# A change to a kernel

A Trainium2 kernel in raw Bass. Each change is traced through the code before it is run; then its result is given, and at the end why.

## The inputs

From the reference program:

~~~python
kernel_name = 'mk_decoder_preln_d4_seqx_r8_66ca7a'
~~~

The reference program's inputs, by name, type and shape:

~~~text
x: float32 [1, 1024, 128]
ctx_1024: float32 [1, 6404, 128]
mask_SxS_bc0: bool [1024, 1024]
mask_BxSxS2_if1: int32 [1, 1024, 6404]
mask_BxS2_bk0: bool [1, 6404]
mask_BxS2_if0: int32 [1, 6404]
L0_attn_Wq: float32 [128, 128]
L0_attn_Wk: float32 [32, 128]
L0_attn_Wv: float32 [32, 128]
L0_attn_Wp: float32 [128, 128]
L0_attn_q_gain: float32 [16]
L0_xattn_Wq: float32 [128, 128]
L0_xattn_Wk: float32 [128, 128]
L0_xattn_Wv: float32 [128, 128]
L0_xattn_hist_W: float32 [128, 256]
L0_xattn_hist_b: float32 [256]
L0_xattn_hist_ln_g: float32 [256]
L0_xattn_hist_ln_b: float32 [256]
L0_xattn_ctx_W1: float32 [256, 64]
L0_xattn_ctx_b1: float32 [64]
L0_xattn_ctx_W2: float32 [64, 1]
L0_xattn_ctx_b2: float32 [1]
L0_xattn_kg_W1: float32 [256, 128]
L0_xattn_kg_b1: float32 [128]
L0_xattn_kg_ln_g: float32 [128]
L0_xattn_kg_ln_b: float32 [128]
L0_xattn_kg_W2: float32 [128, 144]
L0_xattn_kg_b2: float32 [144]
L0_xattn_proj_W: float32 [128, 128]
L0_xattn_proj_b: float32 [128]
L0_ffn_Wg: float32 [128, 8]
L0_ffn_W1: float32 [8, 128, 256]
L0_ffn_W2: float32 [8, 256, 128]
L1_attn_time_decay: float32 [128]
L1_attn_time_first: float32 [128]
L1_attn_time_mix_k: float32 [1, 1, 128]
L1_attn_time_mix_v: float32 [1, 1, 128]
L1_attn_time_mix_r: float32 [1, 1, 128]
L1_attn_W_key: float32 [128, 128]
L1_attn_W_value: float32 [128, 128]
L1_attn_W_receptance: float32 [128, 128]
L1_attn_W_output: float32 [128, 128]
L1_xattn_Wq: float32 [128, 128]
L1_xattn_Wk: float32 [128, 128]
L1_xattn_Wv: float32 [128, 128]
L1_xattn_Wo: float32 [128, 128]
L1_xattn_bo: float32 [128]
L1_ffn_W1: float32 [128, 512]
L1_ffn_b1: float32 [512]
L1_ffn_W2: float32 [512, 128]
L1_ffn_b2: float32 [128]
L2_attn_w_qkv: float32 [384, 128]
L2_attn_w_out: float32 [128, 128]
L2_attn_b_out: float32 [128]
L2_attn_proj: float32 [8, 16, 128]
L2_xattn_q_w: float32 [128, 128]
L2_xattn_q_b: float32 [128]
L2_xattn_kv_w: float32 [128, 256]
L2_xattn_kv_b: float32 [256]
L2_xattn_proj_w: float32 [128, 128]
L2_xattn_proj_b: float32 [128]
L2_ffn_gate_w: bfloat16 [32, 128]
L2_ffn_bias: float32 [32]
L2_ffn_W1: bfloat16 [32, 128, 64]
L2_ffn_W3: bfloat16 [32, 128, 64]
L2_ffn_W2: bfloat16 [32, 64, 128]
L2_ffn_sw1: bfloat16 [64, 128]
L2_ffn_sw3: bfloat16 [64, 128]
L2_ffn_sw2: bfloat16 [128, 64]
L3_attn_Wq: float32 [4, 128, 128]
L3_attn_Wk: float32 [4, 128, 128]
L3_attn_Wv: float32 [4, 128, 128]
L3_attn_Wg: float32 [4, 128, 128]
L3_attn_Wo: float32 [4, 128, 128]
L3_attn_W1: float32 [4, 128, 256]
L3_attn_W2: float32 [4, 256, 128]
L3_attn_ln_scale: float32 [128]
L3_attn_ln_bias: float32 [128]
L3_attn_gn_scale: float32 [4, 128]
L3_attn_gn_bias: float32 [4, 128]
L3_xattn_Wk: float32 [128, 128]
L3_xattn_bk: float32 [128]
L3_xattn_Wv: float32 [128, 128]
L3_xattn_bv: float32 [128]
L3_xattn_Wq: float32 [128, 128]
L3_xattn_bq: float32 [128]
L3_xattn_Woff: float32 [80, 128]
L3_xattn_boff: float32 [80]
L3_xattn_Wo: float32 [128, 128]
L3_xattn_bo: float32 [128]
L3_ffn_W1: float32 [8, 128, 512]
L3_ffn_b1: float32 [8, 512]
L3_ffn_W2: float32 [8, 512, 128]
L3_ffn_b2: float32 [8, 128]
~~~

## The kernel

This version passes the check below. Parts that the changes do not touch are left out, as marked.

~~~python
from contextlib import ExitStack
import concourse.bass as bass
from concourse import mybir
P = 128
T = 1024
NT = T // P
D = 128
H = 16
HD = D // H
S = 6404
KT = (S + P - 1) // P
SP = KT * P
BANK = 512
# ... lines 14 to 16 left out
AX = mybir.AxisListType
# ... lines 18 to 28 left out
    def step(self, ins):
        ins.then_inc(self.sem, 1)
        self.n += 1
        self.eng.wait_ge(self.sem, self.base + self.n)
# ... lines 33 to 42 left out
    def sb(self, name, shape, dt=F32):
        return self.ctx.enter_context(self.nc.sbuf_tensor(self.unique(name), shape, dt))
# ... lines 45 to 58 left out
def bc(ap, shape):
    while ap.ndim < len(shape):
        ap = ap.unsqueeze(ap.ndim)
    return ap.to_broadcast(list(shape))
def mid(ap, n):
    return ap.unsqueeze(1).to_broadcast([ap.shape[0], n, ap.shape[1]])
# ... lines 65 to 68 left out
    def sb(self, name, shape, dt=F32):
        return self.ctx.enter_context(self.nc.sbuf_tensor(name, shape, dt))
# ... lines 71 to 76 left out
    nc, dr = k.nc, k.dram
# ... lines 78 to 88 left out
        kept = s.sem("kept")
# ... lines 90 to 139 left out
        both = s.sb("both", [P, NT, 2])
# ... lines 141 to 206 left out
def project(k, srcT, tiles, w, n, dst, bias=None, act=None):
# ... lines 208 to 211 left out
        product = s.sem("product")
        kept = s.sem("kept")
# ... lines 214 to 237 left out
        kept = s.sem("kept")
# ... lines 239 to 250 left out
def project_add(k, srcT, w, bias=None):
    nc = k.nc
    with Stage(nc) as s:
        product = s.sem("product")
# ... lines 255 to 273 left out
def experts(k, E, F, w1, w2, func, gate=None, b1=None, b2=None):
    nc = k.nc
    FC = F // P
    with Stage(nc) as s:
        hid = s.sb("hid", [P, 2, FC, T])
        up = s.sem("up")
        hid_ready = s.sem("hid_ready")
        down = s.sem("down")
# ... lines 282 to 336 left out
def relu_ffn(k):
    dr = k.dram
    F = 512
    FC = F // P
# ... lines 341 to 355 left out
def choice_ffn(k):
    nc, dr = k.nc, k.dram
    E, F = 8, 256
    FC = F // P
# ... lines 360 to 370 left out
            red = g.sb("red", [P, NT])
# ... lines 372 to 437 left out
    nc, dr = k.nc, k.dram
# ... lines 439 to 443 left out
    nc, dr = k.nc, k.dram
# ... lines 445 to 467 left out
        product = s.sem("product")
# ... lines 469 to 534 left out
def linear_attention(k):
    nc, dr = k.nc, k.dram
    HH, HW = 8, 16
    with Stage(nc) as s:
        wrows = s.sb("wrows", [HW, 2 * HH, D])
        proj = s.sb("proj", [HW, HH, D])
# ... lines 541 to 550 left out
            product = g.sem("product")
            kept = g.sem("kept")
# ... lines 553 to 577 left out
            prod = g.sb("prod", [P, NT, P])
# ... lines 579 to 584 left out
            scores = g.sem("scores")
# ... lines 586 to 605 left out
                def weigh(h):
                    pe.wait_ge(prod_ready, h + 1)
                    if h >= 1:
                        pe.wait_ge(done, h)
                    for t in range(NT):
                        last = nc.tensor.matmul(k.ps[:, 6, t * 32:t * 32 + HW + 1], prod[:, t, :], v1[:, t, h, :],
                                                start=True, stop=True)
                    last.then_inc(sums, 1)
# ... lines 614 to 677 left out
def routed_ffn(k):
    nc, dr = k.nc, k.dram
    E, F, TOP = 32, 64, 4
# ... lines 681 to 689 left out
            raw = g.sb("raw", [P, 3, E * F], BF16)
            before = g.sb("before", [P, P])
            bias = g.sb("bias", [P, E])
# ... lines 693 to 697 left out
            scores = g.sb("scores", [P, NT, E])
# ... lines 699 to 704 left out
            red = g.sb("red", [P, NT])
# ... lines 706 to 771 left out
            hid = g.sb("hid", [P, 2, T])
# ... lines 773 to 776 left out
            silu = g.sem("silu")
            product = g.sem("product")
# ... lines 779 to 847 left out
PARTS = 6
ONE = PARTS * HD
SHIFT = ONE + 1
ROWS = SHIFT + 3
SLOT = 64
# ... lines 853 to 863 left out
        rows = g.sb("rows", [P, KT, D])
# ... lines 865 to 867 left out
        kept = g.sem("kept")
# ... lines 869 to 1005 left out
    nc, dr = k.nc, k.dram
# ... lines 1007 to 1032 left out
HALVES = 2 * PAIRS
# ... lines 1034 to 1067 left out
    half = pieces()
# ... lines 1069 to 1146 left out
                def slot(i):
                    return qstack[:, par, :, :, i * HD:(i + 1) * HD]
# ... lines 1149 to 1215 left out
            def weigh(e):
                _, h, i = e
                p = h // 2
                ts = range(2 * i, min(2 * i + 2, KT))
                if i == 0:
                    pe.wait_ge(values_loaded[p % 2], 16 * (p // 2 + 1))
                    if h:
                        pe.wait_ge(sums_taken, h)
                pe.wait_ge(probs_ready, 2 * (h * KT + ts[-1]) + 2)
                for t in ts:
                    for a in range(2):
                        at = 32 * (2 * a + t % 2)
                        last = nc.tensor.matmul(k.ps[at:at + HD + 1, 3, :], vstack[:, p % 2, a, t, :],
                                                probs[:, (h * KT + t) % slots, a, :],
                                                start=(t < 2), stop=(t >= KT - 2), skip_group_check=True)
                last.then_inc(weighed, 1)
# ... lines 1232 to 1335 left out
def masked_attention(k):
    nc, dr = k.nc, k.dram
    with Stage(nc) as s:
# ... lines 1339 to 1346 left out
        with Stage(nc) as g:
            raw = g.sb("raw", [P, 3, S], I32)
# ... lines 1349 to 1355 left out
            kept = g.sem("kept")
# ... lines 1357 to 1423 left out
def cross_attention(k):
    nc, dr = k.nc, k.dram
    with Stage(nc) as s:
# ... lines 1427 to 1430 left out
        wo = s.sb("wo", [P, D])
        bias = s.sb("bias", [P, 3, D])
# ... lines 1433 to 1453 left out
def causal_programme(lag):
# ... lines 1455 to 1457 left out
    for h in range(HALVES):
        mine = chunks_of(h + 2) if h + 2 < HALVES else []
        if h % 2 == 0 and h + 2 < HALVES:
            p = (h + 2) // 2
            mine = ([("keys", p // 2)] if p % 2 == 0 else []) + [("queries", p)] + mine
# ... lines 1463 to 1482 left out
def causal_attend(k, q, keys, values, later, out):
# ... lines 1484 to 1495 left out
    with Stage(nc) as s:
# ... lines 1497 to 1544 left out
        def _(pool):
# ... lines 1546 to 1556 left out
            half = PARTS * HD
# ... lines 1558 to 1563 left out
        def _(pe):
# ... lines 1565 to 1569 left out
            def piece(e):
# ... lines 1571 to 1580 left out
                for a in range(2):
                    rows = slice(a * SLOT, a * SLOT + SHIFT)
                    last = nc.tensor.matmul(ring(e)[:, a * BANK:a * BANK + n], qturned[rows, p, t * P:(t + 1) * P],
                                            kturned[rows, p // 2, c * BANK:c * BANK + n], start=True, stop=not at_end,
                                            skip_group_check=True)
                if at_end:
                    for a in range(2):
                        last = nc.tensor.matmul(ring(e)[:, a * BANK + n - P:a * BANK + n], k.lower[:], hidden[:], start=False, stop=True,
                                                skip_group_check=True)
                last.then_inc(ring_filled, 1)
            def score(e):
# ... lines 1592 to 1600 left out
                rows = slice(a * SLOT, a * SLOT + ROWS)
                last = nc.tensor.matmul(k.ps[:, v % 3, q0:], kturned[rows, p // 2, t * P:(t + 1) * P],
                                        qturned[rows, p, b * BANK + q0:(b + 1) * BANK], start=True, stop=not masked,
                                        skip_group_check=True)
# ... lines 1605 to 1611 left out
            def weigh(e):
                _, h, i = e
                p, b = divmod(h, 2)
                n = tiles_of(b)
                if i == 0 and h:
                    pe.wait_ge(sums_taken, h)
                pe.wait_ge(probs_ready, 2 * unit_at[h, 2 * i + 1] + 2)
                for t in (2 * i, 2 * i + 1):
                    q0 = first_column(b, t)
                    for a in range(2):
                        at = 32 * (2 * a + t % 2)
                        last = nc.tensor.matmul(k.ps[at:at + HD + 1, 3, q0:], vstack[:, p // 2, t, :],
                                                probs[:, unit_at[h, t] % slots, a, q0:],
                                                start=(t < 2), stop=(t >= n - 2), skip_group_check=True)
                last.then_inc(weighed, 1)
# ... lines 1627 to 1689 left out
                elif e[0] == "weigh" and e[2] == tiles_of(e[1] % 2) // 2 - 1:
# ... lines 1691 to 1696 left out
        def _(dve):
# ... lines 1698 to 1722 left out
            def finish(e):
# ... lines 1724 to 1727 left out
                acc = ring(e)[:, 0:P].rearrange("p (m r) -> p m r", m=4)[:, :, 0:2 * (HD + 1)].rearrange("p m (a r) -> p m a r", a=2)
# ... lines 1729 to 1755 left out
def quantise(k, src, dstT, scale):
    nc = k.nc
    with Stage(nc) as s:
# ... lines 1759 to 1763 left out
        kept = s.sem("kept")
# ... lines 1765 to 1784 left out
def ternary_attention(k):
    nc, dr = k.nc, k.dram
# ... lines 1787 to 1790 left out
    with Stage(nc) as s:
        wT = s.sb("wT", [P, N + D], BF16)
        alpha = s.sb("alpha", [P, 4])
        scale = s.sb("scale", [P, NT])
# ... lines 1795 to 1802 left out
        with Stage(nc) as g:
            rows = g.sb("rows", [P, 4, D])
# ... lines 1805 to 1813 left out
            kept = g.sem("kept")
# ... lines 1815 to 1849 left out
        with Stage(nc) as g:
# ... lines 1851 to 1857 left out
            product = g.sem("product")
# ... lines 1859 to 1872 left out
            def _(dve):
                o = InOrder(dve, order)
                dve.wait_ge(product, 1)
                acc = k.ps[:, 0:4, :].rearrange("p b (j n) -> p (b j) n", j=2)
# ... lines 1877 to 1891 left out
                for src, heads, at, fac in ((q[:], H, 0, var[:, :, 0:H]), (kk, KVH, D, var[:, :, H:H + KVH])):
                    src4 = src.rearrange("p t (h d) -> p t h d", d=HD)
                    dst4 = turn1[:, :, at:at + heads * HD].rearrange("p t (h d) -> p t h d", d=HD)
                    half = HD // 2
# ... lines 1896 to 1910 left out
        with Stage(nc) as g:
            order = g.sem("order")
            product = g.sem("product")
# ... lines 1914 to 1921 left out
            def _(dve):
                o = InOrder(dve, order)
                dve.wait_ge(product, 1)
                acc = k.ps[:, 0:2, :].rearrange("p b (j n) -> p (b j) n", j=4)
# ... lines 1926 to 1928 left out
def context_kernels(k, kern, beside):
    nc, dr = k.nc, k.dram
    C, F = 2 * D, 64
    n = "L0_xattn_"
    with Stage(nc) as s:
        hist_w = s.sb("hist_w", [P, C])
        rows = s.sb("rows", [P, 3, C])
# ... lines 1936 to 1953 left out
        red = s.sb("red", [P, KT])
        with Stage(nc) as g:
# ... lines 1956 to 1961 left out
            product = g.sem("product")
# ... lines 1963 to 2008 left out
        with Stage(nc) as g:
            ehT = g.sb("ehT", [P, 2, SP])
            hid = g.sb("hid", [F, 2, BANK])
            scaled = g.sem("scaled")
# ... lines 2013 to 2017 left out
            up = g.sem("up")
            hid_ready = g.sem("hid_ready")
            down = g.sem("down")
# ... lines 2021 to 2100 left out
        with Stage(nc) as g:
            top = g.sb("top", [P, 4])
            lane = g.sb("lane", [1, 2])
            acc = g.sb("acc", [P, 1])
# ... lines 2105 to 2111 left out
            red = g.sb("red", [1, H])
# ... lines 2113 to 2119 left out
            def _(dve):
# ... lines 2121 to 2148 left out
                by_head = ker[:].rearrange("p (h j) -> p h j", h=H)
# ... lines 2150 to 2192 left out
WINDOW = 4 * ROWS_OUT
# ... lines 2194 to 2197 left out
def convolved_attention(k):
    nc, dr = k.nc, k.dram
    n = "L0_xattn_"
    with Stage(nc) as s:
# ... lines 2202 to 2217 left out
        with Stage(nc) as g:
# ... lines 2219 to 2222 left out
            product = g.sem("product")
            kept = g.sem("kept")
# ... lines 2225 to 2238 left out
            def _(dve):
                o = InOrder(dve, order)
                for i, (src, parts) in enumerate(((qT, qparts), (kT, kparts))):
                    dve.wait_ge(product, i + 1)
                    made = k.ps[:, 2 * i:2 * i + 2, :].rearrange("p a b -> p (a b)")
# ... lines 2244 to 2260 left out
                dve.wait_ge(product, 3)
                for b in range(2):
                    nc.vector.tensor_copy(v[:, 4 * b:4 * b + 4, :, 0:HD],
                                          k.ps[:, 4 + b, :].rearrange("p (t h d) -> p t h d", t=4, h=H)).then_inc(kept, 1)
# ... lines 2265 to 2270 left out
        def load_stacks(sp):
            for i, (stack, wide, use) in enumerate(((qstack, QW, (0, 1, 2, 0, 1, 0)), (kstack, T, (0, 0, 0, 1, 1, 2)))):
                sp.wait_ge(stored[i], 16)
                for slot, part in enumerate(use):
                    for odd in range(2):
                        first = 64 * odd + slot * HD
                        sp.dma_start(stack[first:first + HD],
                                     k.parts_dram[i, part, :, 0:wide].rearrange("(h o d) t -> o d h t", o=2, d=HD)[odd]).then_inc(loaded, 16)
# ... lines 2279 to 2281 left out
        with Stage(nc) as g:
            turned = g.sem("turned")
            kept = g.sem("kept")
# ... lines 2285 to 2291 left out
            def _(dve):
                dve.wait_ge(turned, 1)
                for i in range(WINDOWS):
                    rows = min(WINDOW, T - i * WINDOW)
# ... lines 2296 to 2298 left out
                    nc.vector.tensor_copy(dst, src[:, 0:full, 0:ROWS_OUT]).then_inc(kept, 1)
                    if rest:
                        nc.vector.tensor_copy(outT[:, i * WINDOW + full * ROWS_OUT:T], src[:, full, 0:rest]).then_inc(kept, 1)
        project_add(k, outT, w[:, 3, :], proj_b[:])
def planes(k, qstack, kstack, v, kern, shifts, out, loaded):
# ... lines 2304 to 2307 left out
    with Stage(nc) as s:
# ... lines 2309 to 2315 left out
        bias = s.sb("bias", [P, 2, 2, 4])
# ... lines 2317 to 2323 left out
        scores = s.sem("scores")
# ... lines 2325 to 2365 left out
        def score_at(pe, u, i):
            win, g = divmod(u, 4)
            pair, b = divmod(i, 2)
# ... lines 2369 to 2375 left out
            last.then_inc(scores, 1)
        @block.tensor
        def _(pe):
# ... lines 2379 to 2406 left out
            def weigh(u, ts):
                pe.wait_ge(turned_kept, 2 * kept_before[u + 1] - (1 if 0 in ts else 0))
                if 0 in ts:
                    pe.wait_ge(cleared, 4)
                    if u:
                        pe.wait_ge(done, u)
                for t in ts:
                    for j in range(4):
                        last = nc.tensor.matmul(k.ps[32 * j:32 * j + HD + 1, 7, 0:P], v[:, t, 4 * (u % 4) + j, :],
                                                powerT[:, u % 2, t, j].rearrange("p i r -> p (i r)"),
                                                start=(t == 0), stop=(t == NT - 1), skip_group_check=True)
                if NT - 1 in ts:
                    last.then_inc(weighed, 1)
# ... lines 2420 to 2469 left out
        def _(act):
            def raise_to(u, i, b):
# ... lines 2472 to 2475 left out
                nc.scalar.activation(part, part, ACT.Exp, bias=bias[:, u % 2, 1, i:i + 1], scale=1.0 / TINY).then_inc(powers, 1)
# ... lines 2477 to 2484 left out
            def keep_share(u):
# ... lines 2486 to 2488 left out
                nc.scalar.copy(share[:], k.ps[:, 7, 0:P]).then_inc(share_kept, 1)
# ... lines 2490 to 2512 left out
        def _(dve):
            o = InOrder(dve, order)
            def keep_some(u, i):
                win = u // 4
                pair, b = divmod(i, 2)
                if u % 4 == 0 and i == 0:
                    dve.wait_ge(masks_loaded[win % 2], masks_in(win))
                dve.wait_ge(scores, 4 * u + i + 1)
# ... lines 2521 to 2534 left out
            def place_top(u):
# ... lines 2536 to 2538 left out
                nc.vector.tensor_scalar(bias[:, u % 2, 1, 0:n], bias[:, u % 2, 0, 0:n], 1.0 / TINY, None, ALU.mult).then_inc(top_ready, 1)
            def finish(u):
                win, g = divmod(u, 4)
                dve.wait_ge(share_turned, u + 1)
                acc = k.ps[:, 7, 2 * P:3 * P].rearrange("p (j r) -> p j r", j=4)
# ... lines 2544 to 2546 left out
                nc.vector.tensor_tensor(out[:, win, 32 * g:32 * g + 32].rearrange("p (j d) -> p j d", d=HD), acc[:, :, 0:HD],
                                        bc(inverse[:], [P, 4, HD]), ALU.mult).then_inc(done, 1)
# ... lines 2549 to 2587 left out
CHUNK = 4
CHUNKS_OF_T = NT // CHUNK
LAYERS, RH, RW, RF = 4, 8, 16, 256
# ... lines 2591 to 2593 left out
LINE = 4 * HD
def last_steps():
    return [("chain", c) for c in range(CHUNKS_OF_T)] + [("post", t) for t in range(NT)]
def last_tallies():
    by_pe, by_act, by_dve = Tally(), Tally(), Tally()
    for kind, n in last_steps():
        if kind == "chain":
# ... lines 2601 to 2612 stand in the diff
            by_act.add("dev4", n)
            for e in ("hT3", "qpT", "qp", "off"):
                by_pe.add(e, n)
        else:
            for e in ("used", "shifted", "sampled", "sT"):
                by_dve.add(e, n)
            by_act.add("exp", n)
            for e in ("sT", "ao"):
                by_pe.add(e, n)
    return by_pe, by_act, by_dve
def last_layer(k, out):
    nc, dr = k.nc, k.dram
# ... lines 2625 to 2673 left out
def layers_and_samples(k, hash_loads):
    nc, dr = k.nc, k.dram
    n = "L3_xattn_"
    full, rest = S // P, S % P
    W = CHUNK * P
    by_pe, by_act, by_dve = last_tallies()
    steps = last_steps()
    lines_of = k.table_dram.rearrange("r (h c) -> (r h) c", h=H)
    with Stage(nc) as s:
        table = s.sb("table", [P, 2, NT, 8])
        within = s.sb("within", [P, RH * P])
        powers_in = s.sb("powers_in", [P, 2 * RH])
        blocks = s.sb("blocks", [P, P + 1])
        grow = s.sb("grow", [P, P])
        head_of = s.sb("head_of", [P, RH])
# ... lines 2689 to 2695 stand in the diff
        bq_col = s.sb("bq_col", [P, 1])
        bo = s.sb("bo", [P, D])
        boff = s.sb("boff", [P, HN])
        where = s.sb("where", [P, NT, HN])
        head_row = s.sb("head_row", [P, HN])
        mask = s.sb("mask", [P, KT], I32)
        loads = [(table[:], dr["c_rot16"]), (within[:], dr["c_within"].rearrange("p h n -> p (h n)")),
                 (powers_in[:], dr["c_powers"].rearrange("p j h -> p (j h)")),
                 (blocks[:], dr["c_blocks"]), (grow[:], dr["c_grow"]), (head_of[:], dr["c_head_of"]),
# ... lines 2705 to 2712 stand in the diff
                 (where[:], dr["c_where"]), (head_row[:], dr["c_head_row"]),
                 (mask[:, 0:full], dr["mask_BxS2_if0"][0, 0:full * P].rearrange("(t p) -> p t", p=P))]
        loads += hash_loads
        loads += [(w2[:, i], dr["L3_attn_W2"][i].rearrange("(c p) d -> p c d", p=P)) for i in range(LAYERS)]
        loads += [(raw[:, :, j, :], dr["L3_attn_W" + m].rearrange("l p d -> p l d")) for j, m in enumerate("qkvg")]
# ... lines 2718 to 2721 left out
        mean_v = s.sb("mean_v", [P, LAYERS * RH])
        turn_c = s.sb("turn_c", [P, NT, RW])
# ... lines 2724 to 2727 left out
        X = s.sb("X", [P, CHUNK, D])
        hb = s.sb("hb", [P, CHUNK, D])
        hTc = s.sb("hTc", [P, W])
        stats = s.sb("stats", [P, CHUNK, 6])
        both = s.sb("both", [P, CHUNK, 2])
        var = s.sb("var", [P, CHUNK])
        dev = s.sb("dev", [P, CHUNK])
        inv = s.sb("inv", [P, CHUNK])
        t1 = s.sb("t1", [P, CHUNK, 2 * D])
# ... lines 2737 to 2755 stand in the diff
        qp = k.h
        room = t2[:].rearrange("p t n -> p (t n)")
        pos, a, b = (room[:, j * CHUNK * HN:(j + 1) * CHUNK * HN].rearrange("p (t m) -> p t m", t=CHUNK) for j in range(3))
        c_ = rot[:].rearrange("p t n -> p (t n)")[:, 0:CHUNK * HN].rearrange("p (t m) -> p t m", t=CHUNK)
        index = s.sb("index", [P, NT, HN], U32)
        frac = s.sb("frac", [P, 2, NT, HN])
        line = s.sb("line", [P, 4, HN, LINE])
        room = prod[:].rearrange("p t n -> p (t n)")
# ... lines 2764 to 2772 left out
        vector_done = s.sem("vector_done")
# ... lines 2774 to 2778 left out
        def slot(c, j):
            return (CHUNK * c + j) % (CHUNK + 1)
        def pair(ap):
            return ap.rearrange("p (t n) -> p t n", n=P)
        @block.gpsimd
        def _(pool):
            for t in range(NT):
                if t % CHUNK == 0:
                    pool.wait_ge(vector_done, by_dve("index", t // CHUNK))
                if t >= 4:
                    pool.wait_ge(vector_done, by_dve("used", t - 4))
                for j in range(HN):
                    nc.gpsimd.indirect_dma_start(line[:, t % 4, j, :], None, lines_of,
                                                 bass.IndirectOffsetOnAxis(ap=index[:, t, j:j + 1], axis=0)).then_inc(gathered[t % 4], 16)
        @block.tensor
        def _(pe):
            def turn_tiles(bank, src):
# ... lines 2796 to 2820 stand in the diff
                            for g in range(4):
                                rows = slice(32 * g, 32 * g + 32)
                                last = nc.tensor.matmul(k.ps[:, g, 2 * P * (j % 2):2 * P * (j % 2 + 1)], kqT[rows, j * P:(j + 1) * P],
# ... lines 2824 to 2863 stand in the diff
                            last = nc.tensor.matmul(k.ps[:, 2, j * P:(j + 1) * P], hid[:, m * W + j * P:m * W + (j + 1) * P], w2[:, i, m, :],
                                                    start=(m == 0), stop=(m == 1))
                    last.then_inc(tensor_done, 1)
                pe.wait_ge(vector_done, by_dve("h3", c))
                turn_tiles(3, hb).then_inc(tensor_done, 1)
                pe.wait_ge(vector_done, by_dve("hT3", c))
                nc.tensor.matmul(k.ps[:, 4, 0:W], k.wT[n + "Wq"][:], hTc[:], start=True, stop=True).then_inc(tensor_done, 1)
                for j in range(CHUNK):
                    last = nc.tensor.matmul(k.ps[:, 1, j * P:(j + 1) * P], hTc[:, j * P:(j + 1) * P], k.wT[n + "Wq"][:], start=True, stop=True)
                last.then_inc(tensor_done, 1)
                pe.wait_ge(vector_done, by_dve("qpT", c))
# ... lines 2875 to 2877 left out
            def post(t):
                pe.wait_ge(vector_done, by_dve("sampled", t))
                nc.tensor.transpose(k.ps[:, 5, 0:P], attended[:], k.ident[:]).then_inc(tensor_done, 1)
                pe.wait_ge(vector_done, by_dve("sT", t))
# ... lines 2882 to 2890 left out
        def _(act):
            def root(dst, src, at):
                act.wait_ge(vector_done, at)
                nc.scalar.activation(dst[:], src[:], ACT.Sqrt).then_inc(scalar_done, 1)
            def chain(c):
# ... lines 2896 to 2908 stand in the diff
                root(dev, var, by_dve("var4", c))
            def post(t):
                act.wait_ge(vector_done, by_dve("shifted", t))
                nc.scalar.activation(score[:], score[:], ACT.Exp).then_inc(scalar_done, 1)
            act.wait_ge(loaded, n_loads)
# ... lines 2914 to 2919 left out
        def _(dve):
            o = InOrder(dve, order)
            def centre(src, dst, stats, both, var, dev, inv, at, width):
# ... lines 2923 to 2925 left out
                nc.vector.tensor_scalar(var[:], both[:, :, 1], 1e-5, None, ALU.add).then_inc(vector_done, 1)
# ... lines 2927 to 2939 left out
            def retention(c, i):
                mine = [X[:, j, :] for j in range(CHUNK)]
                centre(mine, hb, stats, both, var, dev, inv, by_act("dev1", c, i), CHUNK).then_inc(vector_done, 1)
                dve.wait_ge(tensor_done, by_pe("hT1", c, i))
                nc.vector.tensor_scalar(hTc[:], k.ps[:, 4, 0:W], ln[:, 0:1], ln[:, 1:2], ALU.mult, ALU.add).then_inc(vector_done, 1)
                dve.wait_ge(tensor_done, by_pe("proj", c, i))
# ... lines 2946 to 2949 left out
                half = [P, CHUNK, 2 * RH, RW // 2]
# ... lines 2951 to 2955 left out
                dve.wait_ge(vector_done, by_dve("rotk", c, i))
                fall = powers_in[:, RH:2 * RH].unsqueeze(1).unsqueeze(3).to_broadcast([P, CHUNK, RH, RW])
                nc.vector.tensor_tensor(heads(rin[:]), heads(rot[:, :, D:2 * D]), fall, ALU.mult).then_inc(vector_done, 1)
                dve.wait_ge(tensor_done, by_pe("turns", c, i))
                o.step(nc.vector.tensor_scalar(qv[:, 0, :], k.ps[:, 4, :], parity[:, 0:1], None, ALU.mult))
                nc.vector.tensor_scalar(qv[:, 1, :], k.ps[:, 4, :], parity[:, 1:2], None, ALU.mult).then_inc(vector_done, 1)
                nc.vector.tensor_tensor(pair(kqT[:, W:2 * W]), pair(k.ps[:, 4, :]), mid(grow[:], CHUNK), ALU.mult).then_inc(vector_done, 1)
                dve.wait_ge(tensor_done, by_pe("kv", c, i))
                o.step(nc.vector.tensor_tensor(kvm[:], pair(k.ps[:, 7, :]), mid(blocks[:, 0:P], CHUNK), ALU.mult))
                for j in range(CHUNK - 2):
                    o.step(grown(c, i, j))
# ... lines 2967 to 2997 stand in the diff
                dve.wait_ge(tensor_done, by_pe("down", c, i))
                o.step(nc.vector.tensor_tensor(X[:], X[:], pair(k.ps[:, 2, :]), ALU.add))
            def chain(c):
                ts = slice(CHUNK * c, CHUNK * c + CHUNK)
                outer = [k.x[:, CHUNK * c + j, :] for j in range(CHUNK)]
                o.step(centre(outer, X, stats, both, var, dev, inv, by_act("dev", c), CHUNK))
                for i in range(LAYERS):
                    retention(c, i)
                o.step(nc.vector.tensor_tensor(k.x[:, ts, :], k.x[:, ts, :], X[:], ALU.add))
                centre(outer, hb, stats, both, var, dev, inv, by_act("dev4", c), CHUNK).then_inc(vector_done, 1)
                dve.wait_ge(tensor_done, by_pe("hT3", c))
                nc.vector.tensor_copy(hTc[:], k.ps[:, 3, 0:W]).then_inc(vector_done, 1)
                dve.wait_ge(tensor_done, by_pe("qpT", c))
                nc.vector.tensor_scalar(qpT[:], k.ps[:, 4, 0:W], bq_col[:, 0:1], None, ALU.add).then_inc(vector_done, 1)
                dve.wait_ge(tensor_done, by_pe("qp", c))
                o.step(nc.vector.tensor_tensor(qp[:, ts, :], pair(k.ps[:, 1, 0:W]), mid(bq[:], CHUNK), ALU.add))
                dve.wait_ge(tensor_done, by_pe("off", c))
# ... lines 3015 to 3033 left out
            def post(t):
                dve.wait_ge(gathered[t % 4], 16 * HN * (t // 4 + 1))
                wide = [P, HN, 2 * HD]
                by_head = score[:].rearrange("p (h j) -> p h j", h=H)
                o.step(nc.vector.tensor_tensor(near[:], line[:, t % 4, :, 0:2 * HD], bc(frac[:, 0, t, :], wide), ALU.mult))
                nc.vector.tensor_tensor(far[:], line[:, t % 4, :, 2 * HD:LINE], bc(frac[:, 1, t, :], wide), ALU.mult).then_inc(vector_done, 1)
                dve.wait_ge(vector_done, by_dve("used", t))
# ... lines 3041 to 3047 left out
                nc.vector.tensor_tensor(by_head, by_head, bc(top[:], [P, H, NEAR]), ALU.subtract).then_inc(vector_done, 1)
                dve.wait_ge(scalar_done, by_act("exp", t))
                o.step(nc.vector.tensor_reduce(top[:], by_head, AX.X, ALU.add))
                o.step(nc.vector.reciprocal(top[:], top[:]))
                o.step(nc.vector.tensor_scalar(top[:], top[:], 0.5, None, ALU.mult))
                o.step(nc.vector.tensor_tensor(by_head, by_head, bc(top[:], [P, H, NEAR]), ALU.mult))
                o.step(nc.vector.tensor_tensor(weighted[:], near[:, :, HD:2 * HD], bc(score[:], [P, HN, HD]), ALU.mult))
                nc.vector.tensor_reduce(attended[:].rearrange("p (h d) -> p h d", h=H),
                                        weighted[:].rearrange("p (h j) d -> p h d j", h=H), AX.X, ALU.add).then_inc(vector_done, 1)
                dve.wait_ge(tensor_done, by_pe("sT", t))
                nc.vector.tensor_copy(attT[:], k.ps[:, 5, 0:P]).then_inc(vector_done, 1)
                mine = k.x[:, t, :]
                dve.wait_ge(tensor_done, by_pe("ao", t))
# ... lines 3061 to 3066 stand in the diff
            by_head_v = raw[:, :, 2, :].rearrange("p l (h d) -> p l h d", d=RW)
            o.step(nc.vector.tensor_reduce(mean_v[:].rearrange("p (l h) -> p l h", l=LAYERS), by_head_v, AX.X, ALU.add))
            o.step(nc.vector.tensor_scalar(mean_v[:], mean_v[:], 1.0 / RW, None, ALU.mult))
            o.step(nc.vector.tensor_tensor(by_head_v, by_head_v,
                                           bc(mean_v[:].rearrange("p (l h) -> p l h", l=LAYERS), [P, LAYERS, RH, RW]), ALU.subtract))
            by_two = turn_c[:].rearrange("p t (f two) -> p t f two", two=2)
            o.step(nc.vector.tensor_copy(by_two, bc(table[:, 0], [P, NT, RW // 2, 2])))
            o.step(nc.vector.tensor_scalar(turn_s[:, :, 0, :], table[:, 1], -1.0, None, ALU.mult))
            o.step(nc.vector.tensor_copy(turn_s[:, :, 1, :], table[:, 1]))
            o.step(nc.vector.tensor_reduce(parity[:], head_of[:].rearrange("p (g v) -> p v g", v=2), AX.X, ALU.add))
# ... lines 3077 to 3085 left out
def deformable_lines(k, loads, first_mask, last_mask, loaded):
    nc, dr = k.nc, k.dram
    n = "L3_xattn_"
    table = k.table_dram
    with Stage(nc) as g:
        bias = g.sb("bias", [P, 2, D])
# ... lines 3092 to 3109 left out
        with Stage(nc) as f:
            product = f.sem("product")
# ... lines 3112 to 3123 left out
            def _(pe):
                for t in range(KT):
# ... lines 3126 to 3130 left out
                    last.then_inc(product, 1)
            @block.vector
            def _(dve):
                both = bias[:].rearrange("p c (h d) -> p h c d", h=H)
                for t in range(KT):
                    dve.wait_ge(product, t + 1)
                    if t >= 3:
                        dve.wait_ge(stored[t % 3], 16 * (t // 3))
                    for nb in range(2):
                        src = k.ps[:, 2 * (t % 4) + nb, 0:2 * D].rearrange("p (c h d) -> p h c d", c=2, h=H)
                        nc.vector.tensor_tensor(lines[:, t % 3, :, nb], src, both, ALU.add).then_inc(line_ready, 1)
            @block.sync
            def _(sp):
# ... lines 3144 to 3149 left out
                half = zero[:, 0:H * LINE // 2].rearrange("p (h r) -> p h r", h=H)
# ... lines 3151 to 3165 left out
        k.ident16 = k.sb("ident16", [P, P], BF16)
# ... lines 3167 to 3169 left out
        k.ps = k.ctx.enter_context(nc.psum_tensor("ps", [P, NBANK, BANK], F32))
# ... lines 3171 to 3184 left out
def constants():
# ... lines 3186 to 3194 left out
    def rotation(width):
        inv = (1.0 / f(10000.0) ** (np.arange(0, width, 2, dtype=f) / f(width))).astype(f)
        ang = pos[:, None] * inv[None, :]
        both = np.stack([np.cos(ang), np.sin(ang)]).astype(f)
# ... lines 3199 to 3205 left out
    blocks = (i[:, None] // 16 == i[None, :] // 16).astype(f)
# ... lines 3207 to 3234 left out
~~~

## The check

Each version is built for the chip and then run in the instruction-level simulator with its race detector on. The run must end, and the outputs must be finite and agree with the reference within bounds. A version can fail by a data race, a semaphore race, a deadlock, NaN or inf, wrong values, a read of memory that it has not written, or a refusal by the build. The simulator fills memory that was never written with NaN and refuses most reads of bytes that still belong to an earlier tile.

## Change 1, to the kernel above

~~~diff
--- before.py
+++ after.py
@@ -2601,12 +2601,13 @@
             by_dve.add("var", n)
             by_act.add("dev", n)
             for i in range(LAYERS):
-                for e in ("var1", "h1", "hT1", "rotq", "rotk", "rin", "qv", "qin", "state", "prod0", "prod1", "prod2", "prod3",
-                          "var2", "y", "yT", "var3", "h2", "hT2"):
+                for e in ("var1", "h1", "hT1", "rotq", "rotk", "rin", "qv", "qin", "state", "prod0", "prod1", "y0", "prod2", "prod3",
+                          "y1", "y2", "yT0", "y3", "yT1", "var3", "h2", "hT2"):
                     by_dve.add(e, n, i)
-                for e in ("dev1", "v", "silu", "kq", "dev2", "dev3", "hid"):
+                for e in ("dev1", "even", "odd", "silu", "kq", "dev2a", "dev2b", "dev3", "hid"):
                     by_act.add(e, n, i)
-                for e in ("hT1", "proj", "sides", "turns", "kv", "scores0", "scores1", "acc", "yT", "wo", "hT2", "up", "down"):
+                for e in ("hT1", "proj", "v", "g", "turns", "kv", "scores0", "carried", "pv0", "scores1", "pv1", "pv2", "norm0", "pv3",
+                          "norm1", "wo", "hT2", "up", "down"):
                     by_pe.add(e, n, i)
             for e in ("var4", "h3", "hT3", "qpT", "index"):
                 by_dve.add(e, n)
@@ -2689,7 +2690,7 @@
         ln = s.sb("ln", [P, 2])
         raw = s.sb("raw", [P, LAYERS, 4, D])
         wo = s.sb("wo", [P, LAYERS, D])
-        gn = s.sb("gn", [P, 2, LAYERS, D])
+        gn = s.sb("gn", [P, 2, LAYERS])
         w1 = s.sb("w1", [P, LAYERS, RF])
         w2 = s.sb("w2", [P, LAYERS, RF // P, D])
         bq = s.sb("bq", [P, D])
@@ -2705,8 +2706,8 @@
                  (ln[:, 0:1], dr["L3_attn_ln_scale"].rearrange("(p a) -> p a", a=1)),
                  (ln[:, 1:2], dr["L3_attn_ln_bias"].rearrange("(p a) -> p a", a=1)),
                  (wo[:], dr["L3_attn_Wo"].rearrange("l p d -> p l d")),
-                 (gn[:, 0], dr["L3_attn_gn_scale"].partition_broadcast(P)),
-                 (gn[:, 1], dr["L3_attn_gn_bias"].partition_broadcast(P)),
+                 (gn[:, 0], dr["L3_attn_gn_scale"].rearrange("l p -> p l")),
+                 (gn[:, 1], dr["L3_attn_gn_bias"].rearrange("l p -> p l")),
                  (w1[:], dr["L3_attn_W1"].rearrange("l p f -> p l f")),
                  (bq[:], row(k, n + "bq", D)), (bq_col[:], dr[n + "bq"].rearrange("(p a) -> p a", a=1)),
                  (bo[:], row(k, n + "bo", D)), (boff[:], row(k, n + "boff", HN)),
@@ -2737,19 +2738,19 @@
         t2 = s.sb("t2", [P, CHUNK, 2 * D])
         rot = s.sb("rot", [P, CHUNK, 2 * D])
         rin = s.sb("rin", [P, CHUNK, D])
-        vs = s.sb("vs", [P, CHUNK, D])
-        silu = s.sb("silu", [P, CHUNK, D])
+        vpar = s.sb("vpar", [P, CHUNK * 2 * D + 2 * RW])
+        siluT = s.sb("siluT", [P, W])
+        eps = s.sb("eps", [P, 1])
+        idle = s.sb("idle", [P, BANK], BF16)
         kqT = k.hT[:, 0:2 * W]
         qv = s.sb("qv", [P, 2, W])
         kvm = s.sb("kvm", [P, CHUNK, D])
         state = s.sb("state", [P, LAYERS, CHUNK + 1, D])
-        scale = hb
-        lift = s.sb("lift", [P, CHUNK, D])
         prod = s.sb("prod", [P, CHUNK, RH * P])
-        y = s.sb("y", [P, CHUNK, D])
-        sq = kvm
-        red = s.sb("red", [P, CHUNK * RH])
-        dev_h = s.sb("dev_h", [P, CHUNK * RH])
+        carried = s.sb("carried", [P, W])
+        rawT = s.sb("rawT", [P, W])
+        sq = kvm[:].rearrange("p t d -> p (t d)")
+        spread_T = hb[:].rearrange("p t d -> p (t d)")
         yT = s.sb("yT", [P, W])
         hid = t1[:].rearrange("p t n -> p (t n)")
         qpT = s.sb("qpT", [P, W])
@@ -2796,25 +2797,40 @@
                 for j in range(CHUNK):
                     last = nc.tensor.transpose(k.ps[:, bank, j * P:(j + 1) * P], src[:, j, :], k.ident[:])
                 return last
+            def between(c, i, n):
+                if c == 0 or i >= LAYERS // 2:
+                    for _ in range(n):
+                        nc.tensor.matmul(k.ps[:, 0, :], k.ident16[:], idle[:], start=True, stop=True)
+            def all_heads(j):
+                both = vpar[:, 2 * j * D:2 * (j + 1) * D + 2 * RW].rearrange("p (a n) -> p a n", a=2)[:, :, 0:D]
+                return both.rearrange("p a (g n) -> p g a n", n=2 * RW)[:, :, :, 0:RW]
             def chain(c):
                 for i in range(LAYERS):
+                    if (c, i) != (0, 0):
+                        between(c, i, 12)
                     pe.wait_ge(vector_done, by_dve("h1", c, i))
                     turn_tiles(4, hb).then_inc(tensor_done, 1)
+                    between(c, i, 2)
                     pe.wait_ge(vector_done, by_dve("hT1", c, i))
-                    for m in range(2):
-                        for j in range(CHUNK):
-                            last = nc.tensor.matmul(k.ps[:, 2 * m + j // 2, 2 * P * (j % 2):2 * P * (j % 2 + 1)], hTc[:, j * P:(j + 1) * P],
-                                                    raw[:, i, 2 * m:2 * m + 2, :].rearrange("p m d -> p (m d)"), start=True, stop=True)
-                        last.then_inc(tensor_done, 1)
+                    for j in range(CHUNK):
+                        last = nc.tensor.matmul(k.ps[:, j // 2, 2 * P * (j % 2):2 * P * (j % 2 + 1)], hTc[:, j * P:(j + 1) * P],
+                                                raw[:, i, 0:2, :].rearrange("p m d -> p (m d)"), start=True, stop=True)
+                    last.then_inc(tensor_done, 1)
+                    for j in range(CHUNK):
+                        last = nc.tensor.matmul(k.ps[:, 2, j * P:(j + 1) * P], hTc[:, j * P:(j + 1) * P], raw[:, i, 2, :],
+                                                start=True, stop=True)
+                    last.then_inc(tensor_done, 1)
+                    nc.tensor.matmul(k.ps[:, 3, :], raw[:, i, 3, :], hTc[:], start=True, stop=True).then_inc(tensor_done, 1)
+                    between(c, i, 2)
                     for m, bank, made in ((0, 4, "rotq"), (1, 6, "rotk")):
                         pe.wait_ge(vector_done, by_dve(made, c, i))
                         for j in range(CHUNK):
                             last = nc.tensor.transpose(k.ps[:, bank, j * P:(j + 1) * P], rot[:, j, m * D:(m + 1) * D], k.ident[:])
                     last.then_inc(tensor_done, 1)
                     pe.wait_ge(vector_done, by_dve("rin", c, i))
-                    pe.wait_ge(scalar_done, by_act("v", c, i))
+                    pe.wait_ge(scalar_done, by_act("odd", c, i))
                     for j in range(CHUNK):
-                        last = nc.tensor.matmul(k.ps[:, 7, j * P:(j + 1) * P], rin[:, j, :], vs[:, j, :], start=True, stop=True)
+                        last = nc.tensor.matmul(k.ps[:, 7, j * P:(j + 1) * P], rin[:, j, :], all_heads(j), start=True, stop=True)
                     last.then_inc(tensor_done, 1)
                     def scores(two):
                         for j in (2 * two, 2 * two + 1):
@@ -2824,40 +2840,52 @@
                                                         qv[rows, :, j * P:(j + 1) * P], start=True, stop=True)
                         last.then_inc(tensor_done, 1)
                     def weigh(j):
-                        acc = k.ps[:, 4, j * P:(j + 1) * P]
-                        nc.tensor.matmul(acc, kqT[:, W + j * P:W + (j + 1) * P], state[:, i, slot(c, j), :], start=True, stop=False,
-                                         skip_group_check=True)
-                        for h in range(RH):
-                            last = nc.tensor.matmul(acc[:, h * RW:(h + 1) * RW], prod[:, j, h * P:(h + 1) * P],
-                                                    vs[:, j, h * RW:(h + 1) * RW], start=False, stop=True, skip_group_check=True)
-                        return last
+                        for a in range(2):
+                            last = nc.tensor.matmul(k.ps[:, 4 + 2 * (j % 2), :], vpar[:, (2 * j + a) * D:(2 * j + a + 1) * D],
+                                                    prod[:, j, :].rearrange("p (g a n) -> p g a n", a=2, n=P)[:, :, a, :],
+                                                    start=(a == 0), stop=(a == 1))
+                        last.then_inc(tensor_done, 1)
+                    def norm(two):
+                        nc.tensor.matmul(k.ps[:, 5, 2 * P * two:2 * P * (two + 1)], blocks[:, 0:P], sq[:, 2 * P * two:2 * P * (two + 1)],
+                                         start=True, stop=True).then_inc(tensor_done, 1)
                     pe.wait_ge(scalar_done, by_act("silu", c, i))
                     pe.wait_ge(scalar_done, by_act("kq", c, i))
                     pe.wait_ge(vector_done, by_dve("qv", c, i))
                     scores(0)
                     pe.wait_ge(vector_done, by_dve("qin", c, i))
                     pe.wait_ge(vector_done, by_dve("state", c, i))
+                    for j in range(CHUNK):
+                        last = nc.tensor.matmul(k.ps[:, 7, j * P:(j + 1) * P], state[:, i, slot(c, j), :],
+                                                kqT[:, W + j * P:W + (j + 1) * P], start=True, stop=True)
+                    last.then_inc(tensor_done, 1)
                     pe.wait_ge(vector_done, by_dve("prod0", c, i))
                     weigh(0)
                     pe.wait_ge(vector_done, by_dve("prod1", c, i))
                     scores(1)
                     weigh(1)
-                    for j in (2, 3):
-                        pe.wait_ge(vector_done, by_dve(f"prod{j}", c, i))
-                        last = weigh(j)
+                    pe.wait_ge(vector_done, by_dve("prod2", c, i))
+                    weigh(2)
+                    pe.wait_ge(vector_done, by_dve("y1", c, i))
+                    norm(0)
+                    weigh(3)
+                    between(c, i, 4)
+                    pe.wait_ge(vector_done, by_dve("y3", c, i))
+                    norm(1)
+                    between(c, i, 3)
+                    for j in range(CHUNK):
+                        if j % 2 == 0:
+                            pe.wait_ge(vector_done, by_dve(f"yT{j // 2}", c, i))
+                        last = nc.tensor.matmul(k.ps[:, 1, j * P:(j + 1) * P], yT[:, j * P:(j + 1) * P], wo[:, i, :], start=True, stop=True)
                     last.then_inc(tensor_done, 1)
-                    pe.wait_ge(vector_done, by_dve("y", c, i))
-                    turn_tiles(6, y).then_inc(tensor_done, 1)
-                    pe.wait_ge(vector_done, by_dve("yT", c, i))
-                    for j in range(CHUNK):
-                        last = nc.tensor.matmul(k.ps[:, 7, j * P:(j + 1) * P], yT[:, j * P:(j + 1) * P], wo[:, i, :], start=True, stop=True)
-                    last.then_inc(tensor_done, 1)
+                    between(c, i, 12)
                     pe.wait_ge(vector_done, by_dve("h2", c, i))
                     turn_tiles(3, hb).then_inc(tensor_done, 1)
+                    between(c, i, 2)
                     pe.wait_ge(vector_done, by_dve("hT2", c, i))
                     for m in range(2):
                         last = nc.tensor.matmul(k.ps[:, m, :], w1[:, i, m * P:(m + 1) * P], hTc[:], start=True, stop=True)
                     last.then_inc(tensor_done, 1)
+                    between(c, i, 2)
                     pe.wait_ge(scalar_done, by_act("hid", c, i))
                     for j in range(CHUNK):
                         for m in range(2):
@@ -2896,13 +2924,22 @@
                 root(dev, var, by_dve("var", c))
                 for i in range(LAYERS):
                     root(dev, var, by_dve("var1", c, i))
-                    act.wait_ge(tensor_done, by_pe("sides", c, i))
-                    sides = k.ps[:, 2:4, :].rearrange("p b (t m d) -> p (b t) m d", t=2, m=2)
-                    nc.scalar.copy(vs[:], sides[:, :, 0, :]).then_inc(scalar_done, 1)
-                    nc.scalar.activation(silu[:], sides[:, :, 1, :], ACT.Silu).then_inc(scalar_done, 1)
+                    act.wait_ge(tensor_done, by_pe("v", c, i))
+                    made = k.ps[:, 2, :].rearrange("p (t g a d) -> p t g a d", g=4, a=2, d=RW)
+                    kept = vpar[:, 0:2 * W].rearrange("p (t a g n) -> p t a g n", a=2, g=4, n=2 * RW)
+                    for a in range(2):
+                        for j in range(CHUNK):
+                            last = nc.scalar.copy(kept[:, j, a, :, a * RW:(a + 1) * RW], made[:, j, :, a, :])
+                        last.then_inc(scalar_done, 1)
+                    act.wait_ge(tensor_done, by_pe("g", c, i))
+                    nc.scalar.activation(siluT[:], k.ps[:, 3, :], ACT.Silu).then_inc(scalar_done, 1)
                     act.wait_ge(tensor_done, by_pe("turns", c, i))
                     nc.scalar.copy(kqT[:, 0:W], k.ps[:, 6, :]).then_inc(scalar_done, 1)
-                    root(dev_h, red, by_dve("var2", c, i))
+                    for two in range(2):
+                        half = slice(2 * P * two, 2 * P * (two + 1))
+                        act.wait_ge(tensor_done, by_pe(f"norm{two}", c, i))
+                        nc.scalar.activation(spread_T[:, half], k.ps[:, 5, half], ACT.Sqrt, bias=eps[:, 0:1],
+                                             scale=1.0 / RW).then_inc(scalar_done, 1)
                     root(dev, var, by_dve("var3", c, i))
                     act.wait_ge(tensor_done, by_pe("up", c, i))
                     nc.scalar.activation(hid, k.ps[:, 0:2, :].rearrange("p b n -> p (b n)"), ACT.Gelu_apprx_tanh).then_inc(scalar_done, 1)
@@ -2967,31 +3004,42 @@
                 grown(c, i, CHUNK - 2).then_inc(vector_done, 1)
                 dve.wait_ge(vector_done, by_dve("state", c, i))
                 o.step(grown(c, i, CHUNK - 1))
-                for two in range(2):
-                    dve.wait_ge(tensor_done, by_pe(f"scores{two}", c, i))
-                    for j in (2 * two, 2 * two + 1):
-                        nc.vector.tensor_tensor(prod[:, j, :].rearrange("p (g n) -> p g n", g=4),
-                                                k.ps[:, 0:4, 2 * P * (j % 2):2 * P * (j % 2 + 1)],
-                                                within[:].rearrange("p (g n) -> p g n", g=4), ALU.mult).then_inc(vector_done, 1)
-                    if two == 0:
-                        dve.wait_ge(scalar_done, by_act("silu", c, i))
-                        o.step(nc.vector.tensor_tensor(scale[:], silu[:], mid(gn[:, 0, i, :], CHUNK), ALU.mult))
-                        o.step(nc.vector.tensor_tensor(lift[:], silu[:], mid(gn[:, 1, i, :], CHUNK), ALU.mult))
-                dve.wait_ge(tensor_done, by_pe("acc", c, i))
-                o.step(nc.vector.tensor_copy(y[:], pair(k.ps[:, 4, :])))
-                o.step(nc.vector.tensor_tensor(sq[:], y[:], y[:], ALU.mult))
-                by_head = y[:].rearrange("p t (h d) -> p (t h) d", d=RW)
-                o.step(nc.vector.tensor_reduce(red[:], sq[:].rearrange("p t (h d) -> p (t h) d", d=RW), AX.X, ALU.add))
-                nc.vector.tensor_scalar(red[:], red[:], 1.0 / RW, 1e-5, ALU.mult, ALU.add).then_inc(vector_done, 1)
-                dve.wait_ge(scalar_done, by_act("dev2", c, i))
-                o.step(nc.vector.reciprocal(red[:], dev_h[:]))
-                o.step(nc.vector.tensor_tensor(by_head, by_head, bc(red[:], [P, CHUNK * RH, RW]), ALU.mult))
-                o.step(nc.vector.tensor_tensor(y[:], y[:], scale[:], ALU.mult))
-                nc.vector.tensor_tensor(y[:], y[:], lift[:], ALU.add).then_inc(vector_done, 1)
-                dve.wait_ge(tensor_done, by_pe("yT", c, i))
-                nc.vector.tensor_copy(yT[:], k.ps[:, 6, :]).then_inc(vector_done, 1)
+                def product(j):
+                    nc.vector.tensor_tensor(prod[:, j, :].rearrange("p (g n) -> p g n", g=4), k.ps[:, 0:4, 2 * P * (j % 2):2 * P * (j % 2 + 1)],
+                                            within[:].rearrange("p (g n) -> p g n", g=4), ALU.mult).then_inc(vector_done, 1)
+                def gathered_heads(j):
+                    mine = slice(j * P, (j + 1) * P)
+                    dve.wait_ge(tensor_done, by_pe(f"pv{j}", c, i))
+                    for g in range(4):
+                        rows = slice(32 * g, 32 * g + 32)
+                        o.step(nc.vector.tensor_tensor(rawT[rows, mine], k.ps[rows, 4 + 2 * (j % 2), g * P:(g + 1) * P],
+                                                       carried[rows, mine], ALU.add))
+                    nc.vector.tensor_tensor(sq[:, mine], rawT[:, mine], rawT[:, mine], ALU.mult).then_inc(vector_done, 1)
+                def scaled(two):
+                    half = slice(2 * P * two, 2 * P * (two + 1))
+                    dve.wait_ge(scalar_done, by_act("dev2b" if two else "dev2a", c, i))
+                    o.step(nc.vector.reciprocal(spread_T[:, half], spread_T[:, half]))
+                    o.step(nc.vector.scalar_tensor_tensor(out=rawT[:, half], in0=spread_T[:, half], scalar=gn[:, 0, i:i + 1],
+                                                          in1=rawT[:, half], op0=ALU.mult, op1=ALU.mult))
+                    nc.vector.scalar_tensor_tensor(out=yT[:, half], in0=rawT[:, half], scalar=gn[:, 1, i:i + 1],
+                                                   in1=siluT[:, half], op0=ALU.add, op1=ALU.mult).then_inc(vector_done, 1)
+                dve.wait_ge(tensor_done, by_pe("scores0", c, i))
+                product(0)
+                product(1)
+                dve.wait_ge(tensor_done, by_pe("carried", c, i))
+                o.step(nc.vector.tensor_copy(carried[:], k.ps[:, 7, :]))
+                gathered_heads(0)
+                dve.wait_ge(tensor_done, by_pe("scores1", c, i))
+                product(2)
+                product(3)
+                gathered_heads(1)
+                gathered_heads(2)
+                dve.wait_ge(scalar_done, by_act("silu", c, i))
+                scaled(0)
+                gathered_heads(3)
+                scaled(1)
                 dve.wait_ge(tensor_done, by_pe("wo", c, i))
-                o.step(nc.vector.tensor_tensor(X[:], X[:], pair(k.ps[:, 7, :]), ALU.add))
+                o.step(nc.vector.tensor_tensor(X[:], X[:], pair(k.ps[:, 1, :]), ALU.add))
                 centre(mine, hb, stats, both, var, dev, inv, by_act("dev3", c, i), CHUNK).then_inc(vector_done, 1)
                 dve.wait_ge(tensor_done, by_pe("hT2", c, i))
                 nc.vector.tensor_scalar(hTc[:], k.ps[:, 3, 0:W], ln[:, 0:1], ln[:, 1:2], ALU.mult, ALU.add).then_inc(vector_done, 1)
@@ -3061,6 +3109,9 @@
                 o.step(nc.vector.tensor_tensor(mine, mine, k.ps[:, 5, P:2 * P], ALU.add))
                 o.step(nc.vector.tensor_tensor(mine, mine, bo[:], ALU.add))
             o.step(nc.vector.memset(state[:], 0.0))
+            o.step(nc.vector.memset(idle[:], 0.0))
+            o.step(nc.vector.memset(vpar[:], 0.0))
+            o.step(nc.vector.memset(eps[:], 1e-5))
             dve.wait_ge(loaded, n_loads)
             o.step(nc.vector.tensor_scalar(free[:], mask[:], -1.0, 1.0, ALU.mult, ALU.add))
             nc.vector.tensor_reduce(few[:, 0:1], free[:], AX.X, ALU.add).then_inc(counted, 1)
~~~

### Trace

1. The diff, hunk by hunk.
 - Tallies: "y0" to "y3", "yT0", "yT1" replace "var2", "y", "yT" on DVE; "even", "odd", "dev2a", "dev2b" on ACT; "v", "g", "carried", "pv0" to "pv3", "norm0", "norm1" on PE.
 - `gn` becomes [P, 2, LAYERS], loaded by `rearrange("l p -> p l")`.
 - Buffers: `vs`, `silu`, `lift`, `y`, `red`, `dev_h` go; `vpar`, `siluT`, `eps`, `idle`, `carried`, `rawT` come; `sq` is a flat view of `kvm`, `spread_T` of `hb`.
 - PE: `between` writes bank 0 from `idle`; projections use banks 0-1, 2, 3; `kv` uses `all_heads`; `carried` bank 7; `weigh` banks 4 and 6; `norm` bank 5; `wo` bank 1.
 - ACT: copies into `vpar`, Silu into `siluT`, Sqrt into `spread_T`.
 - DVE: `product`, `gathered_heads`, `scaled`; X adds bank 1; three memsets at the start.

2. Tally order on PE. Issue: hT1, proj (banks 0-1), v (bank 2), g (bank 3), turns, kv, scores0, carried, pv0, scores1, pv1, pv2, norm0, pv3, norm1, wo, hT2, up, down. The list reads the same. Matmuls complete in program order, so one counter is sound. `between` increments nothing.

3. Tally order on ACT. `for a in range(2)` increments once per a: even, odd; then silu, kq, then dev2a, dev2b, dev3, hid. It matches the list. On DVE: product 0, 1, y0 (the `sq` write), prod2, prod3, y1, y2, yT0, y3, yT1, var3. The list reads prod0, prod1, y0, prod2, prod3, y1, y2, yT0, y3, yT1. It matches.

4. Deadlock over the middle? PE scores1 waits prod1; DVE y0 waits pv0, which PE issues after prod0 and before prod1. DVE waits carried, which PE issues after state, qin and scores0. PE pv1 follows scores1 with no more waits; pv2 waits prod2; norm0 waits y1; pv3 follows norm0; DVE y2 waits pv2, already issued. ACT dev2a waits norm0, DVE yT0 waits dev2a, y3 waits pv3. PE norm1 waits y3, ACT dev2b waits norm1, PE's `wo` waits yT0 and yT1. No cycle appears.

5. Does `weigh` reuse banks safely? pv0 goes to bank 4, pv1 to 6, pv2 to 4, pv3 to 6. pv2 overwrites bank 4, read by y0's four adds. PE waits prod2 before pv2, and prod2 counts after y0 on the same counter; each add is stepped. Closed. pv3 overwrites bank 6, read by y1; `wait_ge(... "y1")` precedes norm(0) and weigh(3). pv0 on bank 4: its readers are the `qv` and `kqT` operations, two increments "qv" and "qin"; PE waits "qin". pv1 on bank 6: ACT's kq copy reads it and PE waits "kq"; DVE reads of bank 6 for rotk, if any, precede.

6. Data of `weigh`. lhsT is `vpar[:, (2j+a)D : (2j+a+1)D]`, [128 keys, 128]. Block a holds, at g*32 + a*16 + d, head 2g+a: `kept[:, j, a, :, a*RW:(a+1)*RW]`, where `vpar` index is t*256 + a*128 + g*32 + n. The rhs is `prod[:, j]` viewed as g, a, n with `[:, :, a, :]`: 4 by 128 = 512 columns. The result at partition g'*32+a*16+d, column g*128+n, is head 2g'+a's value by head 2g+a's score. The a=0 block is zero at the odd rows, so the sum over both blocks gives each row its own parity. `gathered_heads` takes rows 32g, columns g*128: the diagonal. Each value is right. Does `prod`'s order match? The scores write group g, columns 2P*(j%2), from `qv[rows, :, ...]` with dim 2 being parity: a then n. Yes. 512 fp32 columns fill one bank, and start is at a==0.

7. `all_heads(j)`: the slice runs from 256j to 256j+256+32, so 288 wide, viewed as "(a n)" with a=2, n=144, cut to 0:128. Part a starts at 256j + 144a, which is block 1 (offset 128) plus 16. Grouped by 32, first 16: part 0 gives offset g*32+0..15, even heads; part 1 gives 144+g*32 = 128+16+32g, odd heads. Ordered p, g, a, n: head 2g+a. For j=3 the end is 768+288=1056; `vpar` is 4*256+32 = 1056. In range, and the tail is memset though cut away. Can "p a (g n) -> p g a n" be a view? Yes, it only permutes strides 144 and 32. The read holds 3 free dims (4, 2, 16), dense in the innermost.

8. `kv` semantics: bank 7 per j = `rin` transposed by v, with `rin` as lhsT over key tokens, giving [k-dim, v-dim], then masked by `blocks`, as before. The `carried` matmul now uses `state` as lhsT and `kqT[:, W + j*P...]` as rhs: out[v, token], the transpose of the former product. Right orientation for `rawT`. Bank 7 is overwritten by "carried" while DVE reads it for `kvm`: PE waits "state", after the `kvm` step. Closed. The state slot read for j=3 is slot(c,3), written by grown(CHUNK-2), incremented "state". The later grown(CHUNK-1) writes slot j=4, which is a different one of the 5. `grown` reads `kvm` and is stepped before y0 writes `sq` (kvm). Closed.

9. `carried` copy on DVE is stepped and read next. Is PE's next bank 7 write, kv of the next layer, ordered? It waits rin of the next layer, long after. Closed.

10. `sq` per quarter: norm(two) multiplies `blocks[:, 0:P]`, block diagonal of 16, by `sq[:, half]`, giving the per-head sum broadcast on each partition. ACT Sqrt scale 1/16, bias `eps`, equals sqrt(mean+1e-5). The former code also had no mean subtraction here; instead `mean_v` is subtracted from the V weights' columns in `raw[:, :, 2, :]`, which centres v. Consistent. norm0 waits y1, which counts after y0. Good.

11. Bank 5: norm0 writes columns 0:256, norm1 columns 256:512. While ACT reads half 0, may PE write norm1 to the same bank? PE waits "y3" first; y3 comes after `scaled(0)`, which waits dev2a. ACT's read of half 0 has ended. Closed. Post's transposes use bank 5 too; per `last_steps` all chains come first. "off" may use some bank; DVE reads it before the next chain's steps, and norm0 follows many DVE waits.

12. `spread_T` aliases `hb`. ACT writes it after norm0. Last readers of `hb`: hT1's transposes, finished before DVE's hT1. After `scaled(1)` DVE's `centre` writes `hb` anew; reads of `spread_T` end at the first stt. In `scaled`, `reciprocal` is stepped and `rawT` too; the final stt writing `yT` increments only. ACT's dev2b write of half 1 may run beside DVE `scaled(0)` on half 0, disjoint. `yT` half 0: PE reads only after yT0; the next layer's write comes after `wo` waited. Closed.

13. Next: the y increment that is not stepped. `nc.vector.tensor_tensor(sq[:, mine], ...)` writes; the following DVE operation reads other data. `scaled` reads `rawT`, whose adds were stepped. `scaled(0)` writes `rawT` half 0, read by y0's and y1's unstepped squares (tiles 0, 1)? norm0 waited y1 and dev2a follows, so that order holds through PE and ACT. `scaled(1)` likewise through y3. `carried` reread: the next layer rewrites it far later, through PE waits.

14. `gn` column operands: `scalar=gn[:, 0, i:i+1]` is [P,1]. Output channel index is now the partition, so `gn` transposed is right. (norm·gn0 + gn1)·silu equals former silu·gn0·norm + silu·gn1. The loads step 128 elements per source partition column: source `rearrange("l p -> p l")` has inner stride 128, one descriptor per element: slow, yet 512 elements. The passing code loads the mask as "(t p) -> p t" in the same strided form. Does the builder demand a flag for non-contiguous loads? The printed mask load and `hash_loads` show such a form accepted in this list. `n_loads` follows the list, whose length stays equal.

15. Silu: `raw[:, i, 3, :]` as lhsT, `hTc` as rhs gives g transposed in bank 3, 512 wide. `siluT` [v-dim, token], as needed. `siluT` next write: next layer's ACT after "g", whose PE needs hT1 of the next layer, after DVE's yT1. Closed.

16. Bank 3: scores0 writes banks 0-3; PE waits "silu", and "even"/"odd" precede it for bank 2. Banks 0-1 are read by DVE for the rotation; PE waited rotk, and rotq. The lines of the rotation reading banks 0-1 are left out (2946-2955) and unchanged; proj formerly wrote m=0 into banks 0-1 with the same layout. PE's `between(c, i, 2)` after g writes bank 0! Check: the projection q|k sits in banks 0-1 from proj, and this call comes after proj and before "rotq" is waited on.

17. Follow that. `def between(c, i, n)`: `nc.tensor.matmul(k.ps[:, 0, :], k.ident16[:], idle[:], start=True, stop=True)`, active when c == 0. At (0, 0), after g's matmul, two matmuls overwrite all 512 columns of bank 0 with zeros. Bank 0 holds the q and k of tiles j=0, 1 (`k.ps[:, j // 2, ...]`). Readers: DVE after `dve.wait_ge(tensor_done, by_pe("proj", c, i))`. The rotation reads "proj" from banks 0-1 unless the left-out lines read elsewhere; proj was written there before and is written there after. No wait stands between the proj increment and these two matmuls except PE's own v and g. DVE would be reading bank 0 for rotation while PE writes it: an unordered PE write against a DVE read.

18. Could DVE be finished by then? After proj's increment PE runs four matmuls of 128 columns and one of 512, then bank 0 is zeroed. Nothing waits on DVE between. The rotation over [P, 4, 256] takes several instructions. Even were it done in simulated time, no semaphore orders it, so the detector has a conflict. For c=0 this happens in every layer, and for i >= 2 in c=1.

19. The other `between` calls. After hT1: bank 0 before proj; last reader of bank 0 is hid's GELU, PE having waited "hid". After norm0 and norm1: bank 0 scores, read by product(2), (3); PE waited y3, or y1, which count after prod3. After `wo` (bank 1): bank 0 free. After hT2: free. After up: `between(c, i, 2)` stands between the "up" matmuls, which write `k.ps[:, m, :]` for m=0, 1, and `wait_ge(scalar_done, by_act("hid"))`. ACT reads `k.ps[:, 0:2, :]` for GELU after "up". Bank 0 is again overwritten unordered. This reader is printed, so the fault does not rest on the hidden rotation lines.

20. The remaining operands: `idle` is BF16 with `ident16`, memset before; does PE wait for that? At (0,0) the first 12 are skipped and the others follow h1, after the stepped DVE memsets. `vpar` memset precedes ACT's copy, ordered through "v".

21. Weighing. Two `between(c, i, 2)` calls zero bank 0 while results in it still await their reader: after "up" against ACT's GELU read, and after "g" against DVE's rotation. Nothing orders either pair, so the race detector is met first; wrong values or zeros in `hid` would be the later consequence. The forecast is a data race in PSUM bank 0, already in the first chunk's first layer.

Verdict before the run: it fails with a data race (chance of passing: 4 in 100).

### Result

The version failed with a data race.

~~~text
PsumBankConflict: PSUM bank conflict (core 0): DVE READ(ps) and the earlier PE WRITE(ps) both use PSUM bank 0, partitions 0-31, and nothing orders them: the earlier instruction is PE instruction #20962 and engine DVE is only synchronized with PE instructions through #20955.
Prior Instruction I-54025 :  PE Matmult out=[dt.float32@ps_set:[[4096, 128], [1, 512]]] in=[dt.bfloat16@idle_1_set:[[512, 128], [1, 512]], dt.bfloat16@ident16_set:[[128, 128], [1, 128]]] start_tensor_calc=True stop_tensor_calc=True tile_size=(128, 128) tile_position=(0, 0) 
Current Instruction I-55349 : DVE TensorTensor wait:S[tensor_done_1]>=2 out=[dt.float32@t1_2_set:[[1024, 128], [1, 1024]]] in=[dt.float32@ps_set:[[4096, 128], [1, 1024]], dt.float32@turn_c_1_set:[[128, 128], [16, 4], [0, 16], [1, 16]]] op=AluOpType.mult  update:S[order_31]++1
~~~

## Trying a fix

Steps 16 to 19 found this fault. PE #20955 ends "proj", the count `tensor_done` >= 2 that DVE's read into `t1` awaits; v takes #20956 to #20959, g #20960, so #20962 is the second `idle` matmul. The same slip follows "up". Both places need a bank already read out: 4.

~~~diff
--- before.py
+++ after.py
@@ -2798,8 +2798,8 @@
                     last = nc.tensor.transpose(k.ps[:, bank, j * P:(j + 1) * P], src[:, j, :], k.ident[:])
                 return last
-            def between(c, i, n):
+            def between(c, i, n, bank=0):
                 if c == 0 or i >= LAYERS // 2:
                     for _ in range(n):
-                        nc.tensor.matmul(k.ps[:, 0, :], k.ident16[:], idle[:], start=True, stop=True)
+                        nc.tensor.matmul(k.ps[:, bank, :], k.ident16[:], idle[:], start=True, stop=True)
             def all_heads(j):
                 both = vpar[:, 2 * j * D:2 * (j + 1) * D + 2 * RW].rearrange("p (a n) -> p a n", a=2)[:, :, 0:D]
@@ -2822,5 +2822,5 @@
                     last.then_inc(tensor_done, 1)
                     nc.tensor.matmul(k.ps[:, 3, :], raw[:, i, 3, :], hTc[:], start=True, stop=True).then_inc(tensor_done, 1)
-                    between(c, i, 2)
+                    between(c, i, 2, 4)
                     for m, bank, made in ((0, 4, "rotq"), (1, 6, "rotk")):
                         pe.wait_ge(vector_done, by_dve(made, c, i))
@@ -2886,5 +2886,5 @@
                         last = nc.tensor.matmul(k.ps[:, m, :], w1[:, i, m * P:(m + 1) * P], hTc[:], start=True, stop=True)
                     last.then_inc(tensor_done, 1)
-                    between(c, i, 2)
+                    between(c, i, 2, 4)
                     pe.wait_ge(scalar_done, by_act("hid", c, i))
                     for j in range(CHUNK):
~~~

After g, bank 4 held only the transposed `hb`, whose DVE read ended before "hT1", already awaited; the turns overwrite it. After "up", its last reader was y2, covered by the wait for "y3". The other calls keep bank 0, idle there. No count or buffer size changes. The risk is a second fault that the first stopped from showing, in the new bank sharing, the `vpar` layout or the numbers; the orders recounted all hold. Chance of passing: 88 in 100.

The patched version passed the check.

The run confirms that with the calls after g and after "up" sent to bank 4 no race is reported and the outputs agree; the patched version was not run on a chip. The patch cures the fault, adds no wait, and keeps every filler matmul. Both redirected calls were tested together, so that the one after "up" needed mending rests on the printed code and not on a run. No printed line shows another place to mend.

## Why change 1 failed

The deciding rule is on the Trainium skill's PSUM page: TensorE and VectorE on one bank × quadrant at once raise `PSUM_COLLISION`, and the hardware does not keep them apart, so accesses to one bank × quadrant need a semaphore guard or another bank. Before the change PE's next write to bank 0 after "proj" was `scores(0)`, behind "rotq", "rotk" and "qv"; after "up" PE waited for "hid" first. On a chip (not run) the read could collide and return wrong data, or find zeros in place of the projections.

The trace in hindsight. The forecast was right. Steps 16 to 18 decided it. Recounted, one statement in step 12 is false and harmless: it lets ACT's dev2b write run beside DVE's `scaled(0)`. That write waits norm1, which PE issues only after "y3", and "y3" counts after "yT0", so `scaled(0)` has ended by then, as step 11 itself says.

Step 17 left the rotation's bank open because its lines are left out; the message settles it, since the reader takes 1024 columns of `ps` with `turn_c`. Step 5 on rotk's reads, and step 8 on which slot `grown(c, i, CHUNK - 1)` writes, also rested on left-out lines, as did step 14 on the form of `hash_loads`; the pass of the patched version is consistent with all three.

The second fault, in step 19, the call after "up" against ACT's GELU read, stands in the printed code. The failing run stopped before it could show it. The patched version lacks it, as that call now writes bank 4.

To carry over. When filler matmuls are added to keep TensorE busy, list for each call the results still unread in its target PSUM bank, and find the wait between that reader and the filler.
